# A change to a kernel

A Trainium2 kernel in Tile for eight cores. Each change is traced through the code before it is run; then its result is given, and at the end why.

## The inputs

From the reference program:

~~~python
kernel_name = 'mk_conv_preact_d2_conv_nchw384_ef7619'
~~~

The reference program's inputs, by name, type and shape, before any split over the cores:

~~~text
x: bfloat16 [8, 384, 32, 32]
L0_conv_ln_w: bfloat16 [384]
L0_conv_ln_b: bfloat16 [384]
L0_conv_in_proj_w: bfloat16 [1536, 384]
L0_conv_conv_w: bfloat16 [768, 3]
L0_conv_conv_b: bfloat16 [768]
L0_conv_x_proj_w: bfloat16 [56, 768]
L0_conv_dt_proj_w: bfloat16 [768, 24]
L0_conv_dt_proj_b: bfloat16 [768]
L0_conv_A_log: bfloat16 [768, 16]
L0_conv_D: bfloat16 [768]
L0_conv_out_proj_w: bfloat16 [384, 768]
L0_conv_mlp_w1: bfloat16 [1536, 384]
L0_conv_mlp_b1: bfloat16 [1536]
L0_conv_mlp_w2: bfloat16 [384, 1536]
L0_conv_mlp_b2: bfloat16 [384]
L1_conv_gate_w: bfloat16 [384, 4]
L1_conv_gate_b: bfloat16 [4]
L1_conv_w1: bfloat16 [4, 384, 384]
L1_conv_b1: bfloat16 [4, 384]
L1_conv_w2: bfloat16 [4, 384, 384]
L1_conv_b2: bfloat16 [4, 384]
~~~

## The kernel

This version passes the check below. Parts that the changes do not touch are left out, as marked.

~~~python
from contextlib import ExitStack
import ml_dtypes
import numpy as np
import concourse.bass as bass
from concourse import mybir
from concourse.libnrt import PhysicalAddress, get_dma_mask_from_physical, logical_to_physical_core_id
F32 = mybir.dt.float32
BF = mybir.dt.bfloat16
AF = mybir.ActivationFunctionType
ALU = mybir.AluOpType
AX = mybir.AxisListType
ET = mybir.EngineType
P = 128
CT = 3
DB = 6
NS = 16
HT = 12
L = 1024
TC = 512
NB = TC // P
SEGS = ((0, 0, 512), (1, 0, 256), (1, 256, 256))
def input_shard_spec():
    return {"x": (("core_a", "core_b", "hbm"), None, None, None)}
def kernel(tc, ins, outs):
    nc = tc.nc
    out = outs[0]
    with ExitStack() as es:
        es.enter_context(nc.allow_low_precision(reason="bf16 operands"))
        es.enter_context(nc.allow_non_contiguous_dma(reason="small parameter loads"))
        K = Kern(tc, ins, out, es)
        with tc.manual_schedule(engines={ET.PE, ET.Activation, ET.DVE, ET.Pool, ET.SP}):
            K.run()
class Kern:
    ZR = NB * NS * P
    def __init__(self, tc, ins, out, es):
        self.tc, self.nc, self.ins, self.out, self.es = tc, tc.nc, ins, out, es
        self.cp = es.enter_context(tc.tile_pool(name="cp", bufs=1))
        self.ps = es.enter_context(tc.tile_pool(name="ps", bufs=1, space=bass.MemoryType.PSUM))
        self.scanning, self.phase = False, None
        self.dram = es.enter_context(tc.tile_pool(name="dr", bufs=1, space=bass.MemoryType.DRAM))
    def c(self, shape, dt, name, tag=None, bufs=1):
        return self.cp.tile(shape, dt, name=name, tag=tag or name, bufs=bufs)
    def open_banks(self, scanning):
        if self.phase is not None:
            self.phase.close()
        self.phase = self.es.enter_context(ExitStack())
        self.scanning = scanning
        self.pb = self.phase.enter_context(
            self.tc.tile_pool(name="pb%d" % int(scanning) + ("a" if self.turn is None else "b"), bufs=1,
                              space=bass.MemoryType.PSUM)
        )
        self.turn = -1
    turn = None
    def g(self, dt=F32, tag="g"):
        n = 512 if dt == F32 else 1024
        if tag == "g":
            return self.ps.tile([P, n], dt, name="psg", tag="g", bufs=3)
        if tag == "y":
            return self.pb.tile([P, n], dt, name="psy", tag="y", bufs=1)
        if self.scanning:
            return self.pb.tile([P, 2 * n], dt, name="psb", tag="b", bufs=2)
        return self.pb.tile([P, n], dt, name="psb", tag="b", bufs=4)
    def nb(self):
        self.turn = (self.turn + 1) % 7
        return self.g(tag="gb"[self.turn % 2] if self.turn < 6 else "b")
    def act(self, out, in_, func, bias=0.0, scale=1.0):
        return self.nc.scalar.activation(out, in_, func, bias=bias, scale=scale)
    def warm(self, n, ps=None):
        ps = self.nb() if ps is None else ps
        for _ in range(n):
            self.nc.tensor.matmul(
                ps[:].rearrange("p (a b) -> p a b", a=4), lhsT=self.ones[:],
                rhs=self.ones[:].unsqueeze(1).to_broadcast([P, 4, P]), start=True, stop=True,
            )
    def run(self):
        self.open_banks(False)
        self.load()
        self.params()
        sc, sh = self.groupnorm1()
        self.layernorm0(sc, sh)
        self.first_chunk(sc, sh)
        self.open_banks(True)
        self.scan_all()
        self.open_banks(False)
        self.tail()
    def load(self):
        nc, ins = self.nc, self.ins
        self.xt = self.c([P, CT, L], BF, "xt")
        xv = ins["x"][0].rearrange("(k p) h w -> p k (h w)", p=P)
        for k in range(CT):
            (nc.sync, nc.scalar, nc.sync)[k].dma_start(out=self.xt[:, k, :], in_=xv[:, k, :])
        nc.scalar.preload_act_table_set("natural_log_exp_and_others")
        grp = (np.arange(384)[:, None] // 12 == np.arange(384)[None, :] // 12)
# ... lines 94 to 115 left out
        self.cw = self.c([P, DB, 3], BF, "cw")
        nc.gpsimd.dma_start(out=self.cw[:], in_=ins["L0_conv_conv_w"].rearrange("(j p) k -> p j k", p=P))
        self.nat_x = self.c([56, DB * P], BF, "nat_x", tag="hid", bufs=2)
        nc.gpsimd.dma_start(out=self.nat_x[:], in_=ins["L0_conv_x_proj_w"][:, :])
        self.nat_dt = self.c([P, DB, 24], BF, "nat_dt")
        nc.gpsimd.dma_start(out=self.nat_dt[:], in_=ins["L0_conv_dt_proj_w"].rearrange("(j p) r -> p j r", p=P))
        self.alog = self.c([P, DB, NS], BF, "alog")
        nc.gpsimd.dma_start(out=self.alog[:], in_=ins["L0_conv_A_log"].rearrange("(j p) n -> p j n", p=P))
        nc.sync.dma_start_transpose(self.w_in[:, :, DB * P:], wi[DB * P:, :])
    def late_loads(self):
# ... lines 126 to 133 left out
        def small():
            nc.sync.dma_start(out=self.gw[:], in_=ins["L1_conv_gate_w"].rearrange("(k p) e -> p k e", p=P))
            nc.sync.dma_start(out=self.gb[:], in_=ins["L1_conv_gate_b"][:].partition_broadcast(P))
            for e in range(4):
                nc.sync.dma_start(out=self.b2[:, :, e], in_=ins["L1_conv_b2"][e, :].rearrange("(k p) -> p k", p=P))
# ... lines 139 to 143 left out
    def zero_diag(self):
        nc = self.nc
        self.zd = self.dram.tile([P * (self.ZR + 1)], BF, name="zd")
        z = self.c([P, 2048], BF, "zeros", tag="hid", bufs=2)
        nc.gpsimd.memset(z[:], 0.0)
        full = self.zd[0:P * self.ZR].rearrange("(t b r) -> t b r", t=P, b=NB)
        nc.sync.dma_start(out=full, in_=z[:].unsqueeze(1).to_broadcast([P, NB, 2048]))
    def put_diag(self, half=0):
        diag = self.zd[:].rearrange("(t r) -> t r", r=self.ZR + 1)[:, 0:self.ZR]
        diag = diag.rearrange("t (m q) -> t m q", q=P)[:, half * 32:, 0]
        self.nc.sync.dma_start(out=diag, in_=self.bt[:, half:, :, :].rearrange("p h t n -> p (h t n)"))
    def get_diag(self, ch, half, parts=1):
        dg = self.c([P, NB, 8, P], BF, "dg", tag="dg", bufs=3)
        src = self.zd[0:P * self.ZR].rearrange("(t h b n q) -> t h b n q", t=P, h=2, b=NB, n=8)
        self.diag[ch, half] = dg
        m = NB // parts
        return [
            lambda i=i: self.nc.sync.dma_start(
                out=dg[:, i * m:(i + 1) * m, :, :], in_=src[:, half, i * m:(i + 1) * m, :, :]
            )
            for i in range(parts)
        ]
    def get_c(self, ch, half, parts=1):
        cb = self.c([P, 8, TC], BF, "cb", tag="cb", bufs=3)
        self.Cb[ch, half] = cb
        m = 8 // parts
        return [
            lambda i=i: self.nc.sync.dma_start(
                out=cb[:, i * m:(i + 1) * m, :],
                in_=self.cd[ch][half * 8 + i * m:half * 8 + (i + 1) * m, :].partition_broadcast(P),
            )
            for i in range(parts)
        ]
    def load_e1(self):
        self.w_e1 = self.c([P, CT, HT * P], BF, "w_e1", tag="w_in")
        self.nc.sync.dma_start_transpose(self.w_e1[:], self.ins["L1_conv_w1"].rearrange("e d c -> (e d) c"))
    def params(self):
        nc = self.nc
        self.ones = self.c([P, P], BF, "ones")
        nc.gpsimd.memset(self.ones[:], 1.0)
        self.ident = self.c([P, P], BF, "ident")
        nc.gpsimd.affine_select(
            self.ident[:], self.ones[:], pattern=[[1, P]], compare_op=ALU.is_equal, fill=0.0,
            base=0, channel_multiplier=-1,
        )
        self.inv_c = self.c([P, P], BF, "inv_c")
        nc.gpsimd.memset(self.inv_c[:], 1.0 / P)
        self.eps = self.c([P, 1], F32, "eps")
        nc.gpsimd.memset(self.eps[:], 1e-5)
        self.w_x = self.c([P, DB, 64], BF, "w_x")
        nc.gpsimd.memset(self.w_x[:], 0.0)
        self.xtail = self.c([P, DB, 2], BF, "xtail")
        nc.gpsimd.memset(self.xtail[:], 0.0)
        self.st2 = self.c([P, CT, 4, 6], F32, "st2")
        self.e0 = self.c([P, DB, 2, NS], F32, "e0")
        self.state = self.c([P, DB, NS], BF, "state")
        self.dA = [self.c([P, 2, TC], F32, "dA%d" % i) for i in range(5)]
        self.h2 = [self.c([P, 2, TC], BF, "h2_%d" % i) for i in range(4)]
        self.hc = [self.c([P, 2, TC], BF, "hc_%d" % i) for i in range(5)]
        for t in self.dA:
            nc.gpsimd.memset(t[:, :, 0:1], 0.0)
        self.zero_diag()
        self.warm(8)
        self.st1 = self.c([P, CT, 2, 6], F32, "st1")
        for k in range(CT):
            for h in range(2):
                nc.vector.bn_stats(self.st1[:, k, h, :], self.xt[:, k, h * 512:(h + 1) * 512])
    def params2(self):
        nc = self.nc
        pv = self.g(BF)
        nc.tensor.transpose(pv[:, 0:self.nrows], self.rows[0:self.nrows, :], self.ident[0:self.nrows, 0:self.nrows])
        self.vec = self.c([P, 64], F32, "vec")
        nc.vector.tensor_copy(self.vec[:, 0:self.nrows], pv[:, 0:self.nrows])
        def col(name):
            r = self.vec_at[name]
            return lambda k: self.vec[:, r + k:r + k + 1]
        self.v = {n: col(n) for n in self.vec_at}
    def params3(self):
# ... lines 222 to 228 left out
        self.w_dt = self.c([24, DB * P], BF, "w_dt")
        pd = self.g(BF)
        for j in range(DB):
            nc.tensor.transpose(pd[0:24, j * P:(j + 1) * P], self.nat_dt[:, j, :], self.ident[:])
        nc.vector.tensor_copy(self.w_dt[:], pd[0:24, 0:DB * P])
        self.A = self.c([P, DB, NS], F32, "A")
        self.act(self.A[:], self.alog[:], AF.Exp)
        nc.gpsimd.tensor_scalar(self.A[:], self.A[:], -1.0, None, op0=ALU.mult)
        self.dconv = self.c([P, DB, 3, P], BF, "dconv", tag="dconv")
        cwf = self.cwf = self.c([P, DB, 3], F32, "cwf")
        nc.gpsimd.tensor_copy(cwf[:], self.cw[:])
        nc.gpsimd.affine_select(
            self.dconv[:].rearrange("p j k q -> p (j k) q"),
            cwf[:].rearrange("p j k -> p (j k)").unsqueeze(2).to_broadcast([P, DB * 3, P]),
# ... lines 243 to 245 left out
        rD = self.vec_at["L0_conv_D"]
        nc.gpsimd.affine_select(
            self.dskip[:], self.vec[:, rD:rD + DB].unsqueeze(2).to_broadcast([P, DB, P]),
            pattern=[[0, DB], [1, P]], compare_op=ALU.is_equal, fill=0.0, base=0, channel_multiplier=-1,
        )
    def gn_aggr(self, mv, stats, ks):
        for k in ks:
            self.nc.vector.bn_aggr(mv[:, k, 0:2], stats[:, k, :, :])
    def gn_steps(self, mv, nm, ks, kos, out):
# ... lines 255 to 261 left out
        V = nc.vector
        def mms():
            for ko in kos:
                near = [k for k in range(CT) if abs(k - ko) <= 1]
                for k in near:
                    nc.tensor.matmul(
                        pg[:, ko * 4:ko * 4 + 4], lhsT=self.gmat[:, k, ko * P:(ko + 1) * P],
                        rhs=mh[:, k, :, :].rearrange("p a s -> p (a s)"), start=(k == near[0]), stop=(k == near[-1]),
                    )
        pgv = pg[:, 0:CT * 4].rearrange("p (k a s) -> p k s a", k=CT, a=2)
        def rsqrt():
            self.act(sc[:, o], var[:, o], AF.Ln)
            self.act(sc[:, o], sc[:, o], AF.Exp, scale=-0.5)
        pre = [
            lambda: V.tensor_tensor(sq[:, n], mv[:, n, 0:1], mv[:, n, 0:1], op=ALU.mult),
            lambda: V.scalar_tensor_tensor(mv[:, n, 1:2], sq[:, n], 1e-5, mv[:, n, 1:2], op0=ALU.add, op1=ALU.add),
            lambda: V.tensor_copy(mh[:, n, 0, :], mv[:, n]),
            lambda: V.tensor_tensor(mh[:, n, 1, :], mv[:, n], mh[:, n, 0, :], op=ALU.subtract),
        ]
        post = [
            lambda: V.reduce_sum(gm[:, o], pgv[:, o], axis=AX.X),
            lambda: V.scalar_tensor_tensor(
                sq[:, o], gm[:, o, 0:1], 1.0 / 144.0, gm[:, o, 0:1], op0=ALU.mult, op1=ALU.mult
            ),
            lambda: V.scalar_tensor_tensor(
                var[:, o].unsqueeze(2), gm[:, o, 1:2], 1.0 / 12.0, sq[:, o], op0=ALU.mult, op1=ALU.subtract
            ),
            lambda: V.tensor_scalar(var[:, o], var[:, o], 1e-5, None, op0=ALU.max),
            rsqrt,
            lambda: V.scalar_tensor_tensor(
                sh[:, o].unsqueeze(2), gm[:, o, 0:1], -1.0 / 12.0, sc[:, o].unsqueeze(2), op0=ALU.mult, op1=ALU.mult
            ),
        ]
        return pre, mms, post
    def gn_affine(self, mv, nm):
        out = self.gn_tiles(nm)
        pre, mms, post = self.gn_steps(mv, nm, range(CT), range(CT), out)
        for f in pre + [mms] + post:
            f()
        return out[0], out[1]
    def gn_tiles(self, nm):
        return (self.c([P, CT], F32, nm + "sc"), self.c([P, CT], F32, nm + "sh"),
                self.c([P, CT, 2, 2], BF, nm + "mh"), self.g(tag="y"))
    def groupnorm1(self):
        mv = self.c([P, CT, 2], F32, "g1mv")
        self.gn_aggr(mv, self.st1, range(CT))
        r = self.gn_affine(mv, "g1")
        self.xn = self.c([P, CT, L], BF, "xn")
        return r
    def ln_norm(self, h, sc, sh):
        self.ln_scale(h, sc, sh)
        return self.ln_mean(h)
    def ln_scale(self, h, sc, sh):
        s = slice(h * 512, (h + 1) * 512)
        for k in range(CT):
            self.nc.vector.tensor_scalar(
                self.xn[:, k, s], self.xt[:, k, s], sc[:, k:k + 1], sh[:, k:k + 1], op0=ALU.mult, op1=ALU.add
            )
    def ln_mean(self, h, tag="y"):
        s = slice(h * 512, (h + 1) * 512)
        pm = self.g(tag=tag)
        for k in range(CT):
            self.nc.tensor.matmul(pm[:], lhsT=self.inv_c[:], rhs=self.xn[:, k, s], start=(k == 0), stop=(k == 2))
        return pm
    def ln_center(self, h, k, pm, sq, pool):
        s = slice(h * 512, (h + 1) * 512)
        d = self.c([P, 512], BF, "lnd", tag="yg", bufs=6)
        self.nc.vector.scalar_tensor_tensor(
            d[:], pm[:], -1.0 / 3.0, self.xn[:, k, s], op0=ALU.mult, op1=ALU.add
        )
        if pool is None:
            pass
        elif pool:
            self.nc.gpsimd.tensor_tensor(sq[k], d[:], d[:], op=ALU.mult)
        else:
            self.act(sq[k], d[:], AF.Square)
        return d
    def ln_var(self, sq, tag="y"):
        pe = self.g(tag=tag)
        for k in range(CT):
            self.nc.tensor.matmul(pe[:], lhsT=self.inv_c[:], rhs=sq[k], start=(k == 0), stop=(k == 2))
        return pe
    def ln_rstd(self, pe, v=None):
        if v is None:
            v = self.c([P, 512], F32, "lnv", tag="hid", bufs=2)[:]
        self.act(v, pe[:], AF.Ln, bias=self.eps[:], scale=1.0 / 3.0)
        rs = self.c([P, 512], BF, "lnr", tag="yg", bufs=6)
        self.act(rs[:], v, AF.Exp, scale=-0.5)
        return rs
    def ln_out(self, h, ds, rs, act=False):
        s = slice(h * 512, (h + 1) * 512)
        nc = self.nc
        for k in range(CT):
            nc.vector.tensor_tensor(ds[k][:], ds[k][:], rs[:], op=ALU.mult)
            w, b = self.v["L0_conv_ln_w"](k), self.v["L0_conv_ln_b"](k)
            if act:
                self.act(self.xn[:, k, s], ds[k][:], AF.Identity, bias=b, scale=w)
            else:
                nc.vector.tensor_scalar(self.xn[:, k, s], ds[k][:], w, b, op0=ALU.mult, op1=ALU.add)
    def layernorm0(self, sc, sh):
        sq = [self.h2[0][:, 0, :], self.h2[0][:, 1, :], self.h2[1][:, 0, :]]
        self.warm(8)
        pm = self.ln_norm(0, sc, sh)
        self.warm(6)
        ds = [self.ln_center(0, k, pm, sq, False if k < 2 else None) for k in range(CT)]
        self.nc.vector.tensor_tensor(sq[2], ds[2][:], ds[2][:], op=ALU.mult)
        pe = self.ln_var(sq)
        self.params2()
# ... lines 370 to 372 left out
        nc = self.nc
        nc.gpsimd.memset(self.dA[4][:, 0, 0:1], 0.0)
        scale = lambda k: nc.vector.tensor_tensor(ds[k][:], ds[k][:], rs[:], op=ALU.mult)
        wb = lambda k: (self.v["L0_conv_ln_w"](k), self.v["L0_conv_ln_b"](k))
        affine = lambda k: nc.vector.tensor_scalar(self.xn[:, k, 0:TC], ds[k][:], *wb(k), op0=ALU.mult, op1=ALU.add)
        scale(0)
        scale(1)
        affine(0)
        self.act(self.xn[:, 1, 0:TC], ds[1][:], AF.Identity, bias=wb(1)[1], scale=wb(1)[0])
        scale(2)
        affine(2)
        nc.scalar.preload_act_table_set("silu_and_others")
    def first_chunk(self, sc, sh):
# ... lines 386 to 395 left out
        VC = (0, 2)
        pre = {}
        def vconv(j):
            t = pre[j] = self.dA[1 + j // 2][:, 0, :]
            nc.vector.tensor_scalar(t, xms[j][:, 0:TC], self.cwf[:, j, 0:1], None, op0=ALU.mult)
            for k in (1, 2):
                nc.vector.scalar_tensor_tensor(
                    t, xms[j][:, k:k + TC], self.cwf[:, j, k:k + 1], t, op0=ALU.mult, op1=ALU.add
                )
        for j in range(DB):
# ... lines 406 to 410 left out
            xm = self.c([P, TC + 2], BF, "xm0", tag=("xm", "u")[j % 2], bufs=3)
            nc.gpsimd.tensor_copy(xm[:, 0:2], self.xtail[:, j, :])
            if j in (1, 3):
                nc.vector.tensor_copy(xm[:, 2:TC + 2], ps[:])
            else:
                self.act(xm[:, 2:TC + 2], ps[:], AF.Copy)
            nc.gpsimd.tensor_copy(self.xtail[:, j, :], xm[:, TC:TC + 2])
            xms.append(xm)
            if j == 3:
# ... lines 420 to 430 left out
        for j in order:
# ... lines 432 to 434 left out
            if j in VC:
                nc.gpsimd.memset(pre[j][:, 0:1], 0.0)
        sq1 = self.c([P, CT, 512], BF, "xsq", tag="hid", bufs=2)
        sq1 = [sq1[:, k, :] for k in range(CT)]
# ... lines 439 to 451 left out
        nc.vector.tensor_tensor(
            dg[:, :, 0, :], self.ident[:].unsqueeze(1).to_broadcast([P, NB, P]),
            self.bt[:, 0, :, 0:1].to_broadcast([P, NB, P]), op=ALU.mult,
        )
        for i0, i1 in ((1, 2), (2, 4), (4, 8)):
            for tb in range(NB):
                nc.gpsimd.affine_select(
                    dg[:, tb, i0:i1, :], self.bt[:, 0, tb, i0:i1].unsqueeze(2).to_broadcast([P, i1 - i0, P]),
                    pattern=[[0, i1 - i0], [1, P]], compare_op=ALU.is_equal, fill=0.0, base=0, channel_multiplier=-1,
                )
# ... lines 462 to 471 left out
        def squares():
            for k in range(CT):
                self.act(sq1[k], ds1[k][:], AF.Square)
        def var():
            box["pe"] = self.ln_var(sq1, "g")
        def rstd():
            box["rs"] = self.ln_rstd(box["pe"])
        self.ln1 = [squares, var, rstd, lambda: self.ln_out(1, ds1, box["rs"], act=True)]
    def dt_mm(self, ch, js):
        for j in js:
            self.dt_part(ch, j)
        self.dt_evac(ch, js)
    def dt_part(self, ch, j):
        ps = self.g()
        self.nc.tensor.matmul(ps[:], lhsT=self.w_dt[:, j * P:(j + 1) * P], rhs=self.dbc[0:24, :], start=True, stop=True)
        self.box["dt", j] = ps
    def dt_evac(self, ch, js):
        for j in js:
            dt = self.c([P, TC], BF, "dt", tag="dt", bufs=7)
            self.act(dt[:], self.box["dt", j][:], AF.Softplus, bias=self.v["L0_conv_dt_proj_b"](j))
            self.dt[ch, j] = dt
    def u_unit(self, ch, j, eng, pe=False):
        self.u_mul(ch, j, eng)
        self.u_turn(ch, j, pe)
    def u_mul(self, ch, j, eng):
        u = self.box["u", j] = self.c([P, TC + 2], BF, "u", tag="u", bufs=3)
        eng.tensor_tensor(u[:, 0:TC], self.dt[ch, j][:], self.xc[ch, j][:], op=ALU.mult)
    def u_turn(self, ch, j, pe=False):
        nc, u = self.nc, self.box["u", j]
        uT = self.c([P, NB, P], BF, "uT", tag="uT", bufs=6)
        if pe:
            pt = self.g(BF)
            for tb in range(NB):
                nc.tensor.transpose(pt[:, tb * P:(tb + 1) * P], u[:, tb * P:(tb + 1) * P], self.ident[:])
            nc.vector.tensor_copy(uT[:], pt[:, 0:NB * P].rearrange("p (t d) -> p t d", t=NB))
        else:
            nc.sync.dma_start_transpose(uT[:], u[:, 0:TC])
        self.uT[ch, j] = uT
    def dbc_unit(self, ch, evac):
        self.dbc_part(ch, range(DB))
        self.dbc_evac(ch, evac)
    def dbc_part(self, ch, js):
        n0 = ch == 0 or js[0] == 0
        if n0:
            self.box["dbc"] = self.nb() if ch == 0 else self.g()
        for j in js:
            self.nc.tensor.matmul(
                self.box["dbc"][0:64, :], lhsT=self.w_x[:, j, :], rhs=self.xc[ch, j][:], start=(j == js[0] and n0), stop=(j == DB - 1)
            )
    def dbc_evac(self, ch, evac):
        dbc = self.c([64, TC], BF, "dbc", tag="dbc", bufs=1)
        evac(dbc[:], self.box["dbc"][0:64, :])
        self.dbc = dbc
        if ch == 0:
            self.put_c(ch)
    def put_c(self, ch):
        dbc = self.dbc
        cd = self.dram.tile([NS, TC], BF, name="cd%d" % ch)
        self.nc.sync.dma_start(out=cd[:, :], in_=dbc[48:64, :])
        self.cd[ch] = cd
    def bt_unit(self, ch, evac, put=0):
        self.bt_part()
        self.bt_evac(evac, put)
    def bt_part(self):
        pb = self.box["bt"] = self.g(BF)
        for tb in range(NB):
            self.nc.tensor.transpose(
                pb[:, tb * NS:(tb + 1) * NS], self.dbc[32:48, tb * P:(tb + 1) * P], self.ident[32:48, 32:48]
            )
    def bt_evac(self, evac, put=0):
        bt = self.c([P, 2, NB, 8], BF, "bt", tag="bt", bufs=1)
        evac(
            bt[:].rearrange("p h t n -> p t h n"),
            self.box["bt"][:, 0:NB * NS].rearrange("p (t h n) -> p t h n", t=NB, h=2),
        )
        self.bt = bt
        if put:
            self.put_diag(put)
    def mm3(self, ps, w, col0, ch):
        for k in range(CT):
            self.nc.tensor.matmul(
                ps[:], lhsT=w[:, k, col0:col0 + P], rhs=self.xn[:, k, ch * TC:(ch + 1) * TC],
                start=(k == 0), stop=(k == CT - 1),
            )
    def z_part(self, ch, j):
        ps = self.box["z", j] = self.g()
        self.mm3(ps, self.w_in, (DB + j) * P, ch)
    def z_evac(self, ch, js):
        for j in js:
            if ch and j > 2:
                zs = self.c([P, TC + 2], BF, "xm", tag="xm", bufs=3)
            else:
                zs = self.c([P, TC], BF, "zs", tag="zs", bufs=6)
            self.act(zs[:, 0:TC], self.box["z", j][:], AF.Silu)
            self.zs[ch, j] = zs
    def xm_part(self, ch, j):
        ps = self.box["xm", j] = self.g()
        self.mm3(ps, self.w_in, j * P, ch)
    def xm_evac(self, ch, js):
        for j in js:
            xm = self.c([P, TC + 2], BF, "xm", tag="xm", bufs=3)
            self.nc.gpsimd.tensor_copy(xm[:, 0:2], self.xtail[:, j, :])
            self.act(xm[:, 2:TC + 2], self.box["xm", j][:], AF.Copy)
            self.box["xms", j] = xm
    def conv_part(self, ch, j):
        ps = self.box["cv", j] = self.g()
        xm = self.box["xms", j]
        for k in range(3):
            self.nc.tensor.matmul(ps[:], lhsT=self.dconv[:, j, k, :], rhs=xm[:, k:k + TC], start=(k == 0), stop=(k == 2))
    def conv_evac(self, ch, js):
        for j in js:
            xc = self.c([P, TC], BF, "xc", tag="xc", bufs=8)
            self.act(xc[:], self.box["cv", j][:], AF.Silu, bias=self.v["L0_conv_conv_b"](j))
            self.xc[ch, j] = xc
    def plan(self):
# ... lines 587 to 590 left out
        def put(s, f, *a):
            if f.__name__ in act_work or f in (self.ln1[0], self.ln1[2], self.ln1[3]):
                early.setdefault(s // 2, []).append(lambda: f(*a))
            else:
                at.setdefault(s, []).append(lambda: f(*a))
        def group(s, part, evac, ch, js, lag=2, **kw):
            for i, j in enumerate(js):
                put(s + (i if lag else min(i, 1)), part, ch, j)
            put(s + len(js) - 1 + lag, evac, ch, js)
        A, B = (0, 1, 2), (3, 4, 5)
# ... lines 601 to 613 left out
        for i, j in enumerate((2, 3, 4, 5)):
            put(22 + 3 * i, self.u_mul, 0, j, nc.vector if j < 5 else nc.gpsimd)
            put((25, 28, 31, 40)[i], self.u_turn, 0, j)
        for j in A:
# ... lines 618 to 632 left out
        def fetch(half, kind, i):
            if i == 0:
                self.box["f", kind] = (self.get_diag if kind == 0 else self.get_c)(1, half, 2)
            self.box["f", kind][i]()
# ... lines 637 to 639 left out
        for j, s in enumerate((74, 79, 84, 102, 110, 118)):
            put(s, self.u_mul, 1, j, nc.gpsimd if j < 3 else nc.vector)
            put(s + 6, self.u_turn, 1, j)
            put(75 + 2 * j, self.decay0, j)
# ... lines 644 to 652 left out
        def spread(s, f, seg, *work):
            for i, (k, js) in enumerate(work):
                put(s + 2 * i, f, seg, k, js)
# ... lines 656 to 689 left out
    def decay0(self, db):
        first = self.dt[1, db][:].rearrange("p (s t) -> p s t", s=2)[:, :, 0:1].to_broadcast([P, 2, NS])
        self.nc.gpsimd.tensor_tensor(
            self.e0[:, db, :, :], self.A[:, db, :].unsqueeze(1).to_broadcast([P, 2, NS]), first, op=ALU.mult
        )
    def decay0_exp(self, dbs):
        e = self.e0[:, dbs[0]:dbs[-1] + 1, :, :].rearrange("p d s n -> p (d s n)")
        self.act(e, e, AF.Exp)
    def inject(self, seg, db):
        v = self.c([P, NS], BF, "vinj", bufs=3)
        self.nc.gpsimd.tensor_tensor(v[:], self.e0[:, db, seg - 1, :], self.state[:, db, :], op=ALU.mult)
        self.vinj[seg, db] = v
    def scan_all(self):
# ... lines 703 to 705 left out
        LEAD, LAG = 4, 4
# ... lines 707 to 710 left out
        def view(t, w):
            return t[:].rearrange("p a t -> p (a t)").rearrange("p (m t) -> p m t", t=w)
        def emit_exp(p):
            seg, db, n = groups[p]
            ch, off, w = SEGS[seg]
            dA = view(self.dA[p % 5], w)
            for i in range(L // w):
                self.act(
                    dA[:, i, 1:], self.dt[ch, db][:, off + 1:off + w], AF.Exp, scale=self.A[:, db, n + i:n + i + 1]
                )
        def side(s):
            for u in at.get(s, ()):
                u()
# ... lines 724 to 744 left out
        for p, (seg, db, n) in enumerate(groups):
# ... lines 746 to 763 left out
            pb = pbs.pop(p)
            h2 = self.h2[p % 4]
            for i in range(0, L, L if p else TC):
                q = slice(i, i + (L if p else TC))
                nc.vector.tensor_tensor_scan(
                    h2[:].rearrange("p a t -> p (a t)")[:, q], self.dA[p % 5][:].rearrange("p a t -> p (a t)")[:, q],
                    pb[:, q], initial=0.0, op0=ALU.mult, op1=ALU.add,
                )
            if p + LEAD < len(groups):
# ... lines 773 to 778 left out
            for i in range(0, m, m // 2 if last else m):
                q = slice(i, i + (m // 2 if last else m))
                (nc.vector if last else nc.gpsimd).tensor_tensor(
                    view(hc, w)[:, q], view(h2, w)[:, q], self.Cb[ch, n // 8][:, n % 8:n % 8 + m, off:off + w][:, q],
                    op=ALU.mult,
                )
            pend.append((seg, db, n, view(hc, w)))
            if seg < len(SEGS) - 1:
                nc.sync.dma_start(out=self.state[:, db, n:n + m], in_=view(h2, w)[:, :, w - 1])
            if due:
                self.gate_y(*due)
# ... lines 790 to 812 left out
    def gate_y(self, seg, db, yp):
        ch, off, w = SEGS[seg]
        if off == 0:
            self.yg[ch, db] = self.c([P, TC], BF, "yg", tag="yg", bufs=6)
        self.nc.vector.tensor_tensor(
            self.yg[ch, db][:, off:off + w], yp[:, 0:w], self.zs[ch, db][:, off:off + w], op=ALU.mult
        )
    def o_part(self, seg, k, dbs):
        ch, off, w = SEGS[seg]
        if dbs[0] == 0:
            self.box["o", k] = self.g()
        for db in dbs:
            self.nc.tensor.matmul(
                self.box["o", k][:, 0:w], lhsT=self.w_out[:, db, k * P:(k + 1) * P],
                rhs=self.yg[ch, db][:, off:off + w], start=(db == 0), stop=(db == DB - 1),
            )
    def o_evac(self, seg, k, vector=False):
        w = SEGS[seg][2]
        if k == 0:
            self.t1 = self.c([P, CT, w], BF, "t1", tag="dconv")
        if vector:
            self.nc.vector.tensor_copy(self.t1[:, k, :], self.box["o", k][:, 0:w])
        else:
            self.act(self.t1[:, k, :], self.box["o", k][:, 0:w], AF.Copy)
    def m1_part(self, seg, h):
        w = SEGS[seg][2]
        per = TC // w if seg < 2 else 1
        if h % per == 0:
            self.box["bank"] = self.nb() if seg == 2 else self.g()
        ps = self.box["m1", h] = self.box["bank"][:, h % per * w:(h % per + 1) * w]
        for k in range(CT):
            self.nc.tensor.matmul(
                ps, lhsT=self.w_m1[:, k, h * P:(h + 1) * P], rhs=self.t1[:, k, :], start=(k == 0), stop=(k == CT - 1)
            )
    def m1_evac(self, seg, hs):
        w = SEGS[seg][2]
        for h in hs:
            if h % 6 == 0:
                self.box["hid", h // 6] = self.c([P, 6, w], BF, "hid", tag="hid", bufs=2)
            self.act(self.box["hid", h // 6][:, h % 6, :], self.box["m1", h], AF.Gelu, bias=self.v["L0_conv_mlp_b1"](h))
    def m2_part(self, seg, k, hs):
# ... lines 854 to 861 left out
        if seg < 2 and hs[-1] == HT - 1:
            ch, off, w = SEGS[seg]
            t0 = ch * TC + off
            self.nc.tensor.matmul(
                self.box["m2", k][:, 0:w], lhsT=self.ident[:], rhs=self.xt[:, k, t0:t0 + w], start=False, stop=True
            )
    def m2_evac(self, seg, k):
        ch, off, w = SEGS[seg]
        t0 = ch * TC + off
        self.act(
            self.xt[:, k, t0:t0 + w], self.box["m2", k][:, 0:w], AF.Identity, bias=self.v["L0_conv_mlp_b2"](k)
        )
    def m2_stats(self, seg, k):
        ch, off, w = SEGS[seg]
        t0 = ch * TC + off
        for i in range(0, w, 256):
            self.nc.vector.bn_stats(self.st2[:, k, (t0 + i) // 256, :], self.xt[:, k, t0 + i:t0 + i + 256])
    def m2_fin(self, seg, k, part=None):
        ch, off, w = SEGS[seg]
        t0 = ch * TC + off
        x2 = self.xt[:, k, t0:t0 + w]
        if part != 1:
            self.nc.vector.scalar_tensor_tensor(
                x2, self.box["m2", k][:, 0:w], self.v["L0_conv_mlp_b2"](k), x2, op0=ALU.add, op1=ALU.add
            )
        if part == 0:
            return
        for i in range(0, w, 256):
            self.nc.vector.bn_stats(self.st2[:, k, (t0 + i) // 256, :], x2[:, i:i + 256])
    def mlp_last(self):
        for k in range(CT):
            self.o_part(2, k, range(DB - 1, DB))
        for k in range(CT):
            self.o_evac(2, k, k == 1)
        for h in range(HT):
            self.m1_part(2, h)
            self.m1_evac(2, (h,))
        self.nc.scalar.preload_act_table_set("natural_log_exp_and_others")
        self.m2_part(2, 0, range(9))
        self.m2_part(2, 1, range(9))
        for k in range(2):
            self.m2_part(2, k, range(9, HT))
            self.m2_fin(2, k)
        mv = self.c([P, CT, 2], F32, "g2mv")
        self.gn_aggr(mv, self.st2, range(2))
        out = self.gn_tiles("g2")
        prea, mma, posta = self.gn_steps(mv, "g2a", (0, 1), (0,), out)
        preb, mmb, postb = self.gn_steps(mv, "g2b", (2,), (1, 2), out)
        for f in prea:
            f()
        self.m2_part(2, 2, range(HT))
        self.warm(3)
        mma()
        self.warm(6)
        gm, sq, var, floor, rsqrt, shift = posta
        self.m2_fin(2, 2, 0)
        gm()
        self.m2_fin(2, 2, 1)
        sq()
        self.gn_aggr(mv, self.st2, range(2, 3))
        var()
        preb[0]()
        floor()
        rsqrt()
        preb[1]()
        preb[2]()
        shift()
        preb[3]()
        mmb()
        return out[0], out[1], postb
    def tail(self):
        nc, tc = self.nc, self.tc
        sc, sh, post = self.mlp_last()
        xn = self.xn
        def norm(h, k, act=False):
            o, i = xn[:, k, h * TC:(h + 1) * TC], self.xt[:, k, h * TC:(h + 1) * TC]
            if act:
                self.act(o, i, AF.Identity, bias=sh[:, k:k + 1], scale=sc[:, k:k + 1])
            else:
                nc.vector.tensor_scalar(o, i, sc[:, k:k + 1], sh[:, k:k + 1], op0=ALU.mult, op1=ALU.add)
        norm(0, 0)
        part = {}
        for i in range(6):
            part[i] = self.nb()
            nc.tensor.matmul(
                part[i][:], lhsT=self.w_e1[:, 0, i * P:(i + 1) * P], rhs=xn[:, 0, 0:TC], start=True, stop=False
            )
        for f in post[:-2]:
            f()
        post[-2]()
        norm(1, 0)
        post[-1]()
        norm(0, 1)
        norm(0, 2)
        norm(1, 1, True)
        norm(1, 2)
        NT = L // P
        pg = self.g(tag="y")
        def gate(tbs):
            for tb in tbs:
                for k in range(CT):
                    nc.tensor.matmul(
                        pg[:, tb * 4:tb * 4 + 4], lhsT=xn[:, k, tb * P:(tb + 1) * P], rhs=self.gw[:, k, :],
                        start=(k == 0), stop=(k == CT - 1),
                    )
        hds = {}
        for i in range(2):
            hds[0, i] = self.c([P, 6, TC], BF, "hd", tag="dg", bufs=3)
            hds[1, i] = self.c([P, 6, TC], BF, "hd", tag="hid", bufs=2)
        hd = lambda h, e, d: hds[h, e // 2][:, (e % 2) * 3 + d, :]
        def layer1(h, i0, i1):
            for i in range(i0, i1):
                k0 = int(h == 0 and i in part)
                ps = part[i] if k0 else self.nb()
                for k in range(k0, CT):
                    nc.tensor.matmul(
                        ps[:], lhsT=self.w_e1[:, k, i * P:(i + 1) * P], rhs=xn[:, k, h * TC:(h + 1) * TC],
                        start=(k == 0), stop=(k == CT - 1),
                    )
                self.act(hd(h, i // CT, i % CT), ps[:], AF.Relu, bias=self.v["L1_conv_b1"](i))
        gate(range(NT // 2))
        layer1(0, 0, 1)
        gate(range(NT // 2, NT))
        t3 = lambda nm: self.c([P, NT, 4], F32, nm)
        t2 = lambda nm: self.c([P, NT], F32, nm)
        bc = lambda a: a[:].unsqueeze(2).to_broadcast([P, NT, 4])
        sco, m = t3("sco"), t2("gmx")
        pgv = pg[:, 0:NT * 4].rearrange("p (t e) -> p t e", e=4)
        nc.vector.tensor_tensor(sco[:], pgv, self.gb[:].unsqueeze(1).to_broadcast([P, NT, 4]), op=ALU.add)
        nc.vector.reduce_max(m[:], sco[:], axis=AX.X)
        nc.vector.tensor_tensor(sco[:], sco[:], bc(m), op=ALU.subtract)
        self.act(sco[:], sco[:], AF.Exp)
        layer1(0, 1, 4)
        sm = t2("gsum")
        nc.vector.reduce_sum(sm[:], sco[:], axis=AX.X)
        nc.vector.reciprocal(sm[:], sm[:])
        nc.vector.tensor_tensor(sco[:], sco[:], bc(sm), op=ALU.mult)
        rank = self.c([P, NT, 4], F32, "rank")
        for e in range(4):
            nc.vector.memset(rank[:, :, e:e + 1], 4.0 - e)
        oh = self.c([P, NT, 2, 4], F32, "oh")
        v = [t2("v1"), t2("v2")]
        key, km = t3("key"), t2("km")
        for i in range(2):
            nc.vector.reduce_max(v[i][:], sco[:], axis=AX.X)
            nc.vector.tensor_tensor(key[:], sco[:], bc(v[i]), op=ALU.is_equal)
            nc.vector.tensor_tensor(key[:], key[:], rank[:], op=ALU.mult)
            nc.vector.reduce_max(km[:], key[:], axis=AX.X)
            nc.vector.tensor_tensor(oh[:, :, i, :], key[:], bc(km), op=ALU.is_equal)
            if i == 0:
                nc.vector.scalar_tensor_tensor(
                    sco[:], oh[:, :, 0, :], -4.0, sco[:], op0=ALU.mult, op1=ALU.add
                )
        w1 = t2("w1")
        nc.vector.tensor_tensor(w1[:], v[1][:], v[0][:], op=ALU.subtract)
        layer1(0, 4, 6)
        self.act(w1[:], w1[:], AF.Exp)
        nc.vector.tensor_scalar(w1[:], w1[:], 1.0, None, op0=ALU.add)
        nc.vector.reciprocal(w1[:], w1[:])
        w1b = self.c([P, NT], BF, "w1b")
        nc.vector.tensor_copy(w1b[:], w1[:])
        layer1(0, 6, 9)
        anyt = self.c([P, 8], BF, "anyt")
        nc.vector.reduce_max(anyt[:], oh[:].rearrange("p t i e -> p (i e) t"), axis=AX.X)
        pa = self.g(tag="y")
        nc.tensor.matmul(pa[0:1, 0:8], lhsT=self.ones[:, 0:1], rhs=anyt[:], start=True, stop=True)
        w1bc = self.h2[0][:].rearrange("p a t -> p (a t)")
        pws = []
        for h in range(2):
            pw = self.nb()
            for i in range(4):
                nc.tensor.matmul(
                    pw[:, i * P:(i + 1) * P], lhsT=w1b[:, h * 4 + i:h * 4 + i + 1].to_broadcast([P, P]),
                    rhs=self.ident[:], start=True, stop=True,
                )
            pws.append(pw)
        mine = self.c([1, 8], F32, "mine")
        nc.vector.tensor_scalar(mine[:], pa[0:1, 0:8], 1.0, None, op0=ALU.min)
        allf = self.c([1, 8, 8], F32, "allf")
        with tc.collective(replica_groups=[list(range(8))], shared_outs=[allf[:]], sems=1) as cc:
            (recv,) = cc.sems
            inc = cc.remote_dma_broadcast_einops(allf[:], mine[:], remote_sem=recv, repeat="R p f -> S p R f")
            cc.wait_inc(recv, inc, acquire=[allf[:]])
        for h in range(2):
            nc.vector.tensor_copy(w1bc[:, h * 512:(h + 1) * 512], pws[h][:])
        layer1(0, 9, 12)
        fl = self.c([1, 8], BF, "fl")
        nc.vector.reduce_max(fl[:], allf[:].rearrange("p r f -> p f r"), axis=AX.X)
        pf = self.g(tag="y")
        nc.tensor.matmul(pf[:, 0:8], lhsT=self.ones[0:1, :], rhs=fl[:], start=True, stop=True)
        p1 = self.c([P, 4], F32, "p1")
        nc.vector.tensor_copy(p1[:], pf[:, 4:8])
        pd = self.c([P, 4], F32, "pd")
        nc.vector.tensor_tensor(pd[:], pf[:, 0:4], p1[:], op=ALU.subtract)
        def scale(h, es):
            for e in es:
                for d in range(CT):
                    nc.vector.tensor_tensor(hd(h, e, d), hd(h, e, d), cbc[e][:, h * TC:(h + 1) * TC], op=ALU.mult)
        cbc = [self.hc[e][:].rearrange("p a t -> p (a t)") for e in range(4)]
        layer1(1, 0, 6)
        for e in range(4):
            nc.vector.tensor_scalar(
                cbc[e], w1bc[:], pd[:, e:e + 1], p1[:, e:e + 1], op0=ALU.mult, op1=ALU.add
            )
            scale(0, range(e, e + 1))
        bt = []
        for i, c in enumerate((p1, pd)):
            tmp = self.c([P, CT, 4], F32, "btm%d" % i)
            nc.vector.tensor_tensor(tmp[:], self.b2[:], c[:].unsqueeze(1).to_broadcast([P, CT, 4]), op=ALU.mult)
            t = self.c([P, CT], F32, "bt%d" % i)
            nc.vector.reduce_sum(t[:], tmp[:], axis=AX.X)
            bt.append(t)
        res = self.xt
        HC = TC // 2
        pieces = [(k, 0, TC) for k in range(CT)] + [(k, TC + i * HC, HC) for k in range(CT) for i in range(2)]
        every = [self.c([P, 8, TC], BF, "every", tag="cb", bufs=3)[:] for _ in range(CT)]
        for t, n in (("dg", 3), ("w_m1", 1), ("w_m2", 1)):
            both = self.c([P, 2, 8, HC], BF, "every", tag=t, bufs=n)
            every += [both[:, 0], both[:, 1]]
        outp = lambda k: self.out[:, k * P:(k + 1) * P].rearrange("r p h w -> p r (h w)")
        def skip_bias(h):
            for k in range(CT):
                x2 = self.xt[:, k, h * TC:(h + 1) * TC]
                nc.vector.scalar_tensor_tensor(
                    x2, w1bc[:, h * TC:(h + 1) * TC], bt[1][:, k:k + 1], x2, op0=ALU.mult, op1=ALU.add
                )
        skip_bias(0)
        skip_bias(1)
        for k, t0, w in pieces:
            h, s, o = t0 // TC, slice(t0, t0 + w), t0 % TC
            ps = self.nb()
            for e in range(4):
                for d in range(CT):
                    nc.tensor.matmul(
                        ps[:, 0:w], lhsT=self.w_e2[:, d, (e * CT + k) * P:(e * CT + k + 1) * P],
                        rhs=hd(h, e, d)[:, o:o + w], start=(e == 0 and d == 0), stop=(e == 3 and d == CT - 1),
                    )
            nc.vector.scalar_tensor_tensor(
                res[:, k, s], ps[:, 0:w], bt[0][:, k:k + 1], self.xt[:, k, s], op0=ALU.add, op1=ALU.add
            )
            if (k, t0) == (CT - 1, 0):
                layer1(1, 6, 12)
                scale(1, range(4))
        with tc.collective(replica_groups=[list(range(8))], shared_outs=every, sems=len(pieces)) as cc:
            for arm in tc.SwitchCoreId([ET.Pool, ET.SP]):
                first = arm.logical - arm.logical % 8
                rank = arm.logical - first
                phys = [logical_to_physical_core_id(first + r, arm.node_id_4) for r in range(8)]
                if rank:
                    root = PhysicalAddress.from_phys(phys[0], node_id=arm.node_id_4)
                    for i, (k, t0, w) in enumerate(pieces):
                        cc.remote_dma(
                            every[i][:, rank, :], res[:, k, t0:t0 + w], remote_sem=cc.sems[i],
                            pid=root.pnc, routing_id=root.rid,
                            dma_engine_mask=get_dma_mask_from_physical(arm.pa.phys, phys[0]),
                        )
                else:
                    cc.wait_entry_barrier(synchronizes=every)
                    inc = sum(get_dma_mask_from_physical(q, phys[0]).bit_count() for q in phys[1:])
                    for i, (k, t0, w) in enumerate(pieces):
                        s = slice(t0, t0 + w)
                        nc.sync.dma_start(out=outp(k)[:, 0, s], in_=res[:, k, s])
                        cc.wait_inc(cc.sems[i], inc, acquire=[every[i]])
                        nc.sync.dma_start(out=outp(k)[:, 1:, s], in_=every[i][:, 1:, :])
~~~

## The check

Each version is built for the chip and then run in the instruction-level simulator with its race detector on. The run must end, and the outputs must be finite and agree with the reference within bounds. A version can fail by a data race, a semaphore race, a deadlock, NaN or inf, wrong values, a read of memory that it has not written, or a refusal by the build. The simulator fills memory that was never written with NaN and refuses most reads of bytes that still belong to an earlier tile. Tile gives a tile its slot at its first write; tiles of one tag take their slots in the order in which the code first writes them, while other ready work may be reordered; a deadlock over slots is found when the kernel is built.

## Change 1, to the kernel above

~~~diff
--- before.py
+++ after.py
@@ -1059,11 +1059,13 @@
                     nc.vector.tensor_tensor(hd(h, e, d), hd(h, e, d), cbc[e][:, h * TC:(h + 1) * TC], op=ALU.mult)
         cbc = [self.hc[e][:].rearrange("p a t -> p (a t)") for e in range(4)]
         layer1(1, 0, 6)
-        for e in range(4):
-            nc.vector.tensor_scalar(
-                cbc[e], w1bc[:], pd[:, e:e + 1], p1[:, e:e + 1], op0=ALU.mult, op1=ALU.add
-            )
-            scale(0, range(e, e + 1))
+        def scaled(es):
+            for e in es:
+                nc.vector.tensor_scalar(
+                    cbc[e], w1bc[:], pd[:, e:e + 1], p1[:, e:e + 1], op0=ALU.mult, op1=ALU.add
+                )
+                scale(0, range(e, e + 1))
+        scaled(range(1))
         bt = []
         for i, c in enumerate((p1, pd)):
             tmp = self.c([P, CT, 4], F32, "btm%d" % i)
@@ -1071,6 +1073,7 @@
             t = self.c([P, CT], F32, "bt%d" % i)
             nc.vector.reduce_sum(t[:], tmp[:], axis=AX.X)
             bt.append(t)
+        scaled(range(1, 4))
         res = self.xt
         HC = TC // 2
         pieces = [(k, 0, TC) for k in range(CT)] + [(k, TC + i * HC, HC) for k in range(CT) for i in range(2)]
@@ -1082,7 +1085,7 @@
         def skip_bias(h):
             for k in range(CT):
                 x2 = self.xt[:, k, h * TC:(h + 1) * TC]
-                nc.vector.scalar_tensor_tensor(
+                nc.gpsimd.scalar_tensor_tensor(
                     x2, w1bc[:, h * TC:(h + 1) * TC], bt[1][:, k:k + 1], x2, op0=ALU.mult, op1=ALU.add
                 )
         skip_bias(0)
~~~

### Trace

1. The diff, hunk by hunk.
   - Hunk 1 replaces the loop over four experts by a local function `scaled(es)` with the same body, and calls `scaled(range(1))`. It touches `cbc[0..3]` (views of `self.hc[0..3]`), `w1bc` (a view of `self.h2[0]`), `pd`, `p1` and the `hd(0, e, d)` slices, which lie in tag "dg".
   - Hunk 2 calls `scaled(range(1, 4))` after the `bt` loop. The tiles `btm0`, `bt0`, `btm1` and `bt1` are now first written between expert 0 and expert 1.
   - Hunk 3 moves the instruction in `skip_bias` from `nc.vector` to `nc.gpsimd`. It touches `self.xt`, `w1bc` and `bt[1]`, six instructions in all. No pool, tag, shape, semaphore or PSUM tile is added.

2. Names in hunk 1. `scaled` uses `cbc`, `pd`, `p1`, `w1bc` and `scale`. `cbc = [self.hc[e][:].rearrange(...) for e in range(4)]` is bound just above the function. `pd` and `p1` are written by `nc.vector.tensor_copy(p1[:], pf[:, 4:8])` and `nc.vector.tensor_tensor(pd[:], pf[:, 0:4], p1[:], ...)`. `w1bc` is written by the two copies from `pws[h]`. All stand before the first call. The `e` inside `scaled` is local. Does later code use the old loop's final `e`? The `pieces` loop rebinds `for e in range(4)` before `(e * CT + k)`, and `skip_bias` has no `e`. No name is lost.

3. Trips of `scaled`. First call, e=0: `cbc[0]`, [128,1024], takes `w1bc*pd[:,0:1]+p1[:,0:1]`, then `scale(0, range(0,1))` multiplies `hd(0,0,0..2)` by `cbc[0][:, 0:512]`. Second call, e=1: `cbc[1]`, then `hd(0,1,0..2)`, which is `hds[0,0][:,3:6,:]`. Last, e=3: `cbc[3]`, then `hds[0,1][:,3:6,:]`. Every expert gets its factor exactly once, as in the removed loop. Could an expert be scaled twice? `scale(1, range(4))`, called after the piece (2, 0), works on h=1, the "hid" tiles. The h=0 halves are touched by `scaled` alone.

4. Reads after the moved calls. The first reader of scaled `hd(0, ...)` is the matmul in the `pieces` loop, written below both calls. The Relu writers `layer1(0, 0, 12)` stand above both. Could a matmul see unscaled data? Tile's access tracking makes PE wait for the DVE multiplies, since program order is write, then read. `scale(1, ...)` reads all four `cbc[e]` and also comes after.

5. The `bt` loop in its new place. It reads `self.b2`, `p1`, `pd`; i=0 gives `bt0` from `p1`, i=1 gives `bt1` from `pd`. Do these depend on experts 1..3? They read none of `cbc` or `hd`. The tags `btm0`, `btm1`, `bt0`, `bt1` have one buffer each and the tag equals the name, so there is no rotation to disturb. The tag "bt" of `bt_evac` is another tag. The moved allocation order between distinct tags cannot make a slot cycle here, because no slot of a shared tag changes its predecessor.

6. The "dg", "cb" and "hid" tags. `hds[0,0]`, `hds[0,1]` take "dg", and `every` takes a third "dg" tile later. Their tile calls and first writes keep their order: Relu in `layer1(0, ...)`, then the collective's writes. Nothing in the diff writes a new tile of these tags.

7. Operands of the Pool instruction. `x2` is `self.xt[:, k, h*512:(h+1)*512]`, [128,512] bf16 in SBUF; `w1bc[:, h*512:(h+1)*512]` is [128,512] bf16 in SBUF; `bt[1][:, k:k+1]` is [128,1] fp32 in SBUF. Does any of them lie in PSUM, which the Trainium skill says GpSimd can never access? `bt[1]` comes from `self.c`, the SBUF pool "cp"; `w1bc` is `self.h2[0]`, also `self.c`; `xt` is `self.c`. The PSUM operand `ps` stays in the DVE instruction `res[:, k, s], ps[:, 0:w], bt[0]...`. The placement is legal.

8. Is the instruction itself legal on Pool? Printed Pool work includes `tensor_tensor`, `tensor_scalar` with an immediate, `tensor_copy`, `memset` and `affine_select`. A printed `gpsimd.scalar_tensor_tensor` does not exist. The Trainium skill says GpSimd runs two-input elementwise work, at about half DVE's speed, and it names no ban on this form; it does not say outright that Pool accepts it. Scalar times tensor plus tensor is two elementwise operators over two streams and one per-partition value, so the form fits the two read FIFOs. This remains the one residual risk of a refusal by the build.

9. Values on Pool. (w1bc * bt1[k]) + x2 with mult then add is the same formula; the output is bf16 in both versions. Input and output `x2` coincide exactly, element for element, so an in-place pass reads each element before its write. Each Q7 core works on its own 16 partitions of all three operands, and no operand crosses cores.

10. Order around the Pool writes. Before: `bt1` and `w1bc` written on DVE; `xt` written last by `m2_fin` on DVE for seg 2, and read by `norm` on ACT and DVE. Is `norm(1, 1, True)`, an ACT read of `xt[:, 1, 512:1024]`, ordered before the Pool write? That is a tracked write-after-read across engines and Tile generates the wait, as it had to when the writer was DVE. After: the DVE `scalar_tensor_tensor` into `res[:, k, s]` reads and overwrites `xt`, a tracked RAW and WAW from Pool. Pieces: k=0, t0=0 needs Pool op 1; the piece (2, 768) needs Pool op 6. Then `cc.remote_dma` reads `res` after the DVE writes.

11. Can Pool's queue order make a cycle? Under `manual_schedule` Pool keeps written order: the earlier collective on `allf`, then six `skip_bias` instructions, then the `SwitchCoreId([ET.Pool, ET.SP])` arms. The six wait on DVE work (`bt1`, `w1bc`), which waits on `allf`, finished earlier in Pool's own order. DVE's pieces wait on Pool's six. The DVE work the six need is written before them and waits for no later Pool instruction. The chain is acyclic. `h2[0]` and `hc` are also used by `scan_all`, partly left out, but its Pool and DVE uses are earlier in program order and tracked.

12. Port sharing. A two-input Pool instruction can block a DVE instruction with two SBUF inputs or in a two-port mode. The Trainium skill describes this as a lock held for one instruction, which costs time. No order changes.

13. Weighing. The reordering in hunks 1 and 2 preserves every write-before-read pair, and no counts, slots or semaphores move. The riskiest new access is Pool's in-place write of `xt`; it is closed by the tracked dependence to `res[:, k, s], ps[:, 0:w], bt[0]...`. The only open point is whether the build takes `scalar_tensor_tensor` on Pool; all operands are in SBUF and the form is elementwise. The forecast is a pass, with a refusal by the build as the likeliest alternative.

Verdict before the run: it passes the check (chance of passing: 69 in 100).

### Result

The version was refused by the build.

~~~text
ValueError: I-3454: Engine Pool is invalid for TensorScalarPtr instruction. Must be DVE. A scalar_tensor_tensor runs only on the Vector engine (DVE), and the compiler refuses the program. Use nc.vector.scalar_tensor_tensor
~~~

## Trying a fix

Step 8 left this refusal open. The message's TensorScalarPtr on Pool is `nc.gpsimd.scalar_tensor_tensor` in `skip_bias`, the only printed one. The bias must stay on Pool, so its multiply and add become two `tensor_tensor` instructions, with an fp32 product kept in `self.dA[k]`, idle throughout the tail.

~~~diff
--- before.py
+++ after.py
@@ -1086,7 +1086,9 @@
             for k in range(CT):
                 x2 = self.xt[:, k, h * TC:(h + 1) * TC]
-                nc.gpsimd.scalar_tensor_tensor(
-                    x2, w1bc[:, h * TC:(h + 1) * TC], bt[1][:, k:k + 1], x2, op0=ALU.mult, op1=ALU.add
+                prod = self.dA[k][:, h, :]
+                nc.gpsimd.tensor_tensor(
+                    prod, w1bc[:, h * TC:(h + 1) * TC], bt[1][:, k:k + 1].to_broadcast([P, TC]), op=ALU.mult
                 )
+                nc.gpsimd.tensor_tensor(x2, prod, x2, op=ALU.add)
         skip_bias(0)
         skip_bias(1)
~~~

Pool already runs `tensor_tensor` with a broadcast operand and fp32 output in `decay0`, and with fp32 and bf16 inputs and a bf16 output in `inject`. The product stays fp32, so rounding to bf16 still comes after the add. `self.dA[0..2]` adds no space, and six distinct halves are written after the tracked scans. A left-out line that reuses a `dA` tag is unlikely. The remaining risk is a fault that the refusal hid. Chance of passing: 88 in 100.

The patched version passed the check.

The pass confirms that the build takes both `tensor_tensor` forms on Pool and that the outputs agree; the patched version was not run on a chip. The patch cures the fault for the check. All three hunks keep their purpose; the cost is twelve Pool instructions in place of six, and use of `self.dA[0..2]`. The forecast's word on left-out lines reusing a `dA` tag was a guess. The printed code shows no other place to mend.

## Why change 1 failed

The rule that decides the case is one of engine and instruction, apart from operands: a `scalar_tensor_tensor` is taken on DVE alone, wherever its tensors and its scalar lie. The rule comes from the build's own message. Before the change the engine name in `nc.vector.scalar_tensor_tensor` was the protection of `skip_bias`; nothing in its shapes, dtypes or memory was.

On a chip. The build refuses this version, so no program exists and nothing reaches a chip.

The trace in hindsight. Step 8 went wrong in its weighing. It asked the right question, noted that "A printed `gpsimd.scalar_tensor_tensor` does not exist", and then reasoned that the form "fits the two read FIFOs", as if any elementwise form with legal memory were accepted on Pool. Step 13 kept the refusal only as the alternative.

The printed code pointed the other way without proving it. `decay0`, `inject` and `u_mul` give Pool only `tensor_tensor`, `params3` gives it `tensor_scalar` with an immediate, while every `scalar_tensor_tensor` printed in the kernel before the change goes to `nc.vector` or its alias `V`.

Step 7's "The placement is legal" covers memory only, not the instruction. Step 11 calls the six Pool instructions unable to form a cycle. The patched version puts twelve Pool instructions in the same place and passes, which bears out that conclusion. One reason given there is false: `allf` is not "finished earlier in Pool's own order". By default `cc.wait_inc` executes nothing and holds no engine; this core's later accesses to `allf`, here the DVE `reduce_max` into `fl`, wait for the count. The Pool instructions wait for it through that DVE work. Steps 2 to 6 on the moved `scaled` calls hold: the patched version leaves those lines unchanged and passes.

To carry over. When a change moves an instruction from `nc.vector` to `nc.gpsimd`, check that Pool accepts that very instruction, apart from whether its operands lie in SBUF. A `scalar_tensor_tensor` is DVE only, while two `tensor_tensor` instructions, the first with a broadcast [128,1] operand, built on Pool here.
